# A change to a kernel

A Trainium2 kernel in raw Bass. Each change is traced through the code before it is run; then its result is given, and at the end why.

## The inputs

From the reference program:

~~~python
kernel_name = 'mk_sandwich_d1_jaxref_r8_bd52fb'
_drawn_inputs = setup_inputs
def setup_inputs(seed: int=0):
    np.random.seed(seed)
    _w = jnp.asarray
    def _L0_attn_setup():
        import jax, jax.numpy as jnp
        import numpy as np
        B, S, E, H = (2, 256, 256, 16)
        NOPE, ROPE, VD = (128, 64, 128)
        QH = NOPE + ROPE
        LORA = 64
        ROPE_THETA = 10000.0
        EPS = 1e-06
        def _rope(xp, cos, sin):
            d2 = xp.shape[-1] // 2
            x1, x2 = (xp[..., :d2], xp[..., d2:])
            return jnp.concatenate([x1 * cos - x2 * sin, x2 * cos + x1 * sin], axis=-1)
        key = jax.random.key(seed)
        ks = jax.random.split(key, 5)
        sd = lambda n: 1.0 / np.sqrt(n)
        return {'x': jax.random.normal(ks[0], (B, S, E), jnp.float32), 'wq': jax.random.normal(ks[1], (E, H * QH), jnp.float32) * sd(E), 'wkv_a': jax.random.normal(ks[2], (E, LORA + ROPE), jnp.float32) * sd(E), 'wkv_b': jax.random.normal(ks[3], (LORA, H * (NOPE + VD)), jnp.float32) * sd(LORA), 'wo': jax.random.normal(ks[4], (H * VD, E), jnp.float32) * sd(H * VD), 'kv_norm_scale': jnp.ones((LORA,), jnp.float32)}
    _L0_attn_in = _L0_attn_setup()
    def _L0_ffn_setup():
        import jax, jax.numpy as jnp
        import numpy as np
        B, S, H = (1, 128, 256)
        F = 128
        E = 16
        K = 2
        NS = 1
        ROUTE_SCALE = 1.0
        key = jax.random.key(seed)
        ks = jax.random.split(key, 8)
        def w(k, shape, fan_in):
            return jax.random.normal(k, shape, jnp.float32) * fan_in ** (-0.5)
        return {'hidden_states': jax.random.normal(ks[0], (B, S, H), jnp.float32), 'gate_w': w(ks[1], (H, E), H), 'expert_bias': jnp.zeros((E,), jnp.float32), 'shared_gate_w': w(ks[2], (H, F * NS), H), 'shared_up_w': w(ks[3], (H, F * NS), H), 'shared_down_w': w(ks[4], (F * NS, H), F * NS), 'experts_gate_up': w(ks[5], (E, H, 2 * F), H), 'experts_down': w(ks[6], (E, F, H), F)}
    _L0_ffn_in = _L0_ffn_setup()
    _d = {'L0_attn_x': _L0_attn_in['x'], 'L0_attn_wq': _L0_attn_in['wq'], 'L0_attn_wkv_a': _L0_attn_in['wkv_a'], 'L0_attn_wkv_b': _L0_attn_in['wkv_b'], 'L0_attn_wo': _L0_attn_in['wo'], 'L0_attn_kv_norm_scale': _L0_attn_in['kv_norm_scale'], 'L0_ffn_gate_w': _L0_ffn_in['gate_w'], 'L0_ffn_expert_bias': _L0_ffn_in['expert_bias'], 'L0_ffn_shared_gate_w': _L0_ffn_in['shared_gate_w'], 'L0_ffn_shared_up_w': _L0_ffn_in['shared_up_w'], 'L0_ffn_shared_down_w': _L0_ffn_in['shared_down_w'], 'L0_ffn_experts_gate_up': _L0_ffn_in['experts_gate_up'], 'L0_ffn_experts_down': _L0_ffn_in['experts_down']}
    _x0 = _d['L0_attn_x']
    _d['L0_attn_x'] = jax.random.normal(jax.random.fold_in(jax.random.key(seed), 1), (1, 2048, 256), dtype=_x0.dtype)
    del _x0
    return _d
def setup_inputs(seed=0):
    import zlib
    import numpy as np
    out = dict(_drawn_inputs(seed))
    spreads = {'L0_attn_kv_norm_scale': (1.0, 0.2), 'L0_ffn_expert_bias': (0.0, 0.1)}
    factors = {}
    for name, (base, spread) in spreads.items():
        noise = np.random.default_rng([zlib.crc32(name.encode()), seed]).standard_normal(out[name].shape)
        drawn = base * np.exp(spread * noise) if base else spread * noise
        out[name] = jnp.asarray(drawn.astype(out[name].dtype))
    for name, factor in factors.items():
        out[name] = (out[name] * factor).astype(out[name].dtype)
    return out
~~~

## The kernel

This version passes the check below. Parts that the changes do not touch are left out, as marked.

~~~python
from contextlib import ExitStack
import concourse.bass as bass
from concourse import mybir
F32 = mybir.dt.float32
F16 = mybir.dt.float16
BF16 = mybir.dt.bfloat16
U32 = mybir.dt.uint32
ALU = mybir.AluOpType
ACT = mybir.ActivationFunctionType
AX = mybir.AxisListType
P = 128
S, E = 2048, 256
NT = S // P
KE = E // P
H, NOPE, ROPE, VD, LORA = 16, 128, 64, 128, 64
QH = NOPE + ROPE
DK = LORA + ROPE
NP = H // 2
CQ = 512
NC = S // CQ
TC = CQ // P
HG = 4
NG = H // HG
# ... lines 24 to 26 left out
TOPK = 2
MT = (TOPK * S + NE * (P - 1)) // P + 1
GT = NT + MT
XR = 4
SM_SCALE = float(QH) ** -0.5
LN_EPS, RMS_EPS = 1e-5, 1e-6
WS = 64.0
RAW = KE * 2 * F + E
LAG = 2
# ... lines 36 to 41 stand in the diff
C_BLK = C_SEL + 32
C_IOTA = C_BLK
C_TOK = C_IOTA + NE
C_ROW = C_TOK + NT
C_TILE = C_ROW + 2
C_END = C_TILE + MT
C_TAB = C_END
def attention_moe(nc, x, wq, wkv_a, wkv_b, wo, kv_scale, gate_w, bias, sh_gate, sh_up, sh_down,
                  ex_gu, ex_down, c32_d, c16_d, out):
    with ExitStack() as ctx:
        def sb(name, shape, dt=F32):
            return ctx.enter_context(nc.sbuf_tensor(name, shape, dt))
        def sem(name):
            return ctx.enter_context(nc.semaphore(name))
        c32 = sb("c32", [P, C_END])
# ... lines 57 to 73 left out
        var = sb("var", [P, NT])
        std = sb("std", [P, NT])
# ... lines 76 to 79 left out
        mrow = sb("mrow", [P, 2, TC], BF16)
# ... lines 81 to 100 left out
        A = sb("A", [P, 8192])
        B = sb("B", [P, 4096])
        C = sb("C", [P, 4096])
        D = sb("D", [P, 4096])
        wq_raw = A[:, 0:KE * H * QH].rearrange("p (k h c) -> p k h c", k=KE, h=H)
# ... lines 106 to 115 left out
        xs = B[:, :].rearrange("p (t e) -> p t e", t=NT)
# ... lines 117 to 128 left out
        ysb3, x13 = (B[:, i * TC * E:(i + 1) * TC * E].rearrange("p (t e) -> p t e", t=TC) for i in (2, 3))
        xn3 = [D[:, i * CQ:(i + 1) * CQ] for i in range(2)]
        yb, xb = (t[:, 0:TC * E].rearrange("p (t e) -> p t e", t=TC) for t in tails)
        xnb = [t[:, TC * E:TC * E + CQ] for t in tails]
# ... lines 133 to 139 stand in the diff
        wo_raw = D[:, 0:4096].rearrange("p (h e) -> p h e", h=H)
        Pacc = D[:, 0:2048].rearrange("p (r s q) -> p r s q", r=2, s=2)
        minus_m = D[:, 2048:4096].rearrange("p (r s q) -> p r s q", r=2, s=2)
# ... lines 143 to 155 left out
        identb, mask_qk, mask_kq, negident, zerob, before, onesb = (c16[:, i * P:(i + 1) * P] for i in range(7))
        xn2_d = nc.dram_tensor("xn2_rows", (S, E), F32, kind="Internal").ap()
        x1_d = nc.dram_tensor("x1_rows", (S, E), F32, kind="Internal").ap()
        res_d = nc.dram_tensor("results", (GT * P, E), F32, kind="Internal").ap()
# ... lines 160 to 166 stand in the diff
        kva_ready, kva_done = map(sem, ("kva_ready", "kva_done"))
        kfin_ready, kt_ready, kh_done, kl_done = map(sem, ("kfin_ready", "kt_ready", "kh_done", "kl_done"))
        wt_ready, wt_done, wf_ready, wfh_done, wfl_done = map(sem, (
            "wt_ready", "wt_done", "wf_ready", "wfh_done", "wfl_done"))
        small_hi, small_lo, pe_hi, pe_lo = map(sem, ("small_hi", "small_lo", "pe_hi", "pe_lo"))
        dve_seq = sem("dve_seq")
        qb_ready, lat_hi, lat_lo, x_free, rot_done, rot_hi, rot_lo = map(sem, (
            "qb_ready", "lat_hi", "lat_lo", "x_free", "rot_done", "rot_hi", "rot_lo"))
        tab_in = [sem(f"tab_in_{g}") for g in range(NC)]
        q_moved = [sem(f"q_moved_{i}") for i in range(12)]
        mx_ready, mx_free, m_ready, primed, seeded = map(sem, (
            "mx_ready", "mx_free", "m_ready", "primed", "seeded"))
        wide_ready, wide_done = map(sem, ("wide_ready", "wide_done"))
        st_ready, exp_done, pv_done, sum_done, l_done, o_free = map(sem, (
            "st_ready", "exp_done", "pv_done", "sum_done", "l_done", "o_free"))
        raw_gu_in = [sem(f"raw_gu_in_{r}") for r in range(2)]
        raw_dn_in = [sem(f"raw_dn_in_{r}") for r in range(2)]
        shared_in, raw_hi, raw_lo = map(sem, ("shared_in", "raw_hi", "raw_lo"))
        den_read, log_out = sem("den_read"), sem("log_out")
        den_ready, t1_ready, on_ready, t2_ready, ont_ready, mo_ready, ysb_ready = map(sem, (
# ... lines 187 to 194 left out
        xg_in = [sem(f"xg_in_{r}") for r in range(XR)]
        res_out = [sem(f"res_out_{r}") for r in range(XR)]
        ex_ready, exh_done, exl_done, gu_ready, silu_done, h_ready, ht_ready, hh_done, hl_done, dn_done, yo_ready = map(
            sem, ("ex_ready", "exh_done", "exl_done", "gu_ready", "silu_done", "h_ready", "ht_ready", "hh_done",
                  "hl_done", "dn_done", "yo_ready"))
        own_in = [sem(f"own_in_{g}") for g in range(NC)]
        got_in = [sem(f"got_in_{k}") for k in range(len(OUT_PARTS))]
        shift_ready, normed, out_ready, out_done = map(sem, ("shift_ready", "normed", "out_ready", "out_done"))
# ... lines 203 to 210 left out
        def spread_slots(qc, p):
            nq = qc + (p == NP - 1)
            first = units(nq) // 2 + 3 - (nq > qc == 0) * 2
            if Q_IN_LOOP(qc):
                first = max(first, 15)
# ... lines 216 to 227 stand in the diff
                return QT_A[:, h, w]
# ... lines 229 to 234 stand in the diff
            return 3 * tiles_of(qc) - 3
# ... lines 236 to 262 left out
        def rope_raw(k, x):
            return wq_raw[:, k, :, NOPE + HR * x:NOPE + HR * (x + 1)].rearrange("p (g h) c -> p g h c", h=HG)
        block = ctx.enter_context(nc.Block())
        @block.sync
        def _(sp):
# ... lines 268 to 275 stand in the diff
                         ).then_inc(map_zero, 16)
            sp.wait_ge(kfin_ready, 1)
            sp.dma_start(tab_c, rope_d[:, :, 0:CQ]).then_inc(tab_in[0], 16)
            sp.wait_ge(wf_ready, H)
            sp.dma_start(tab_d, rope_d[:, :, CQ:2 * CQ]).then_inc(tab_in[1], 16)
# ... lines 281 to 288 stand in the diff
            def move_rot(G, i):
                sp.wait_ge(rot_lo, 2 * G + i + 1)
                rows = slice(LORA + HR * i, LORA + HR * (i + 1))
                for s in range(HG):
                    h = G % NG * HG + s
                    sp.dma_start(qt(G // NG, h, slice(0, 2))[rows],
                                 stage_of(G, 2 + i)[HR * s:HR * (s + 1)]).then_inc(moved(G, 2 + i)[0], 16)
            def move_half(G, i):
                sp.wait_ge(rot_lo, 2 * G + i + 1)
                for x in range(2):
                    rows = slice(LORA + HR * x, LORA + HR * (x + 1))
                    for s in range(HG):
                        h = G % NG * HG + s
                        st = stage_of(G, 2 + i)[HR * s:HR * (s + 1)].rearrange("p w (x q) -> p w x q", x=2)
                        sp.dma_start(qt(G // NG, h, slice(0, 2))[rows][:, :, i * CQ // 2:(i + 1) * CQ // 2],
                                     st[:, :, x]).then_inc(moved(G, 2 + i)[0], 16)
# ... lines 305 to 319 left out
            def rows_of(qc, lnt, x1):
                tiles = slice(qc * TC, (qc + 1) * TC)
# ... lines 322 to 377 left out
            for g in range(NC):
                tiles = slice(g * TC, (g + 1) * TC)
# ... lines 380 to 395 left out
        def _(pool):
            def add_up(qc, p, half):
# ... lines 398 to 401 left out
                for kt in range(1, KT):
# ... lines 403 to 409 left out
                    else:
                        pool.wait_ge(sum_done, CR_SUM + n0 + kt)
# ... lines 412 to 426 stand in the diff
                    out=dst, out_offset=None, in_=rows,
                    in_offset=bass.IndirectOffsetOnAxis(ap=index, axis=0)).then_inc(done, 16)
            pool.wait_ge(in_const, 32)
# ... lines 430 to 459 left out
            for (g, first, n), got in zip(OUT_PARTS, got_in):
                for j in range(first, n):
                    for k in range(TOPK):
# ... lines 463 to 486 stand in the diff
            for h in range(H + 1):
                if h < H:
# ... lines 489 to 491 left out
                    copy(wT[:, h % 2, :], ps[:, 4 + h % 2, 0:384]).then_inc(wt_done, 1)
                if h > 0:
                    g = h - 1
                    act.wait_ge(wf_ready, g + 1)
                    o = LORA * (g % 2)
                    copy(WO[o:o + LORA, g // 2, :], ps[o:o + LORA, 6 + g % 2, 128:384])
# ... lines 498 to 511 stand in the diff
            def seed(qc, p, kt):
                if kt >= tiles_of(qc):
                    p, kt = p + 1, kt - tiles_of(qc)
                if kt == 0:
                    act.wait_ge(wide_done, 2 * (qc * NP + p) + 2)
                c0, bk = max(kt - TC * qc, 0) * P, 2 * (kt % ST_RING)
                act.wait_ge(exp_done, CR_EXP - ST_RING + first_kt(qc) + p * tiles_of(qc) + kt + 1)
                copy(ps[:, bk:bk + 2, c0:], minus_m[:, p % 2, :, c0:]).then_inc(seeded, 1)
            def stage_free(G, slot):
                if G < 2 * NG:
                    if G > 1:
                        act.wait_ge(*moved(G - 2, slot))
                elif slot < 2:
                    act.wait_ge(*moved(G - 1, slot + 2))
                else:
                    act.wait_ge(*moved(G, slot - 2))
# ... lines 528 to 545 stand in the diff
                n0 = first_kt(qc) + p * KT
                cuts = (KT // 2, KT - 5)
                G = (qc + 1) * NG + p // 2
                for kt in range(KT):
                    n = n0 + kt
                    c0 = max(kt - TC * qc, 0) * P
# ... lines 552 to 559 stand in the diff
                        seed(qc, p, kt + ST_RING)
# ... lines 561 to 569 left out
                    if qc and p == 4 and kt == KT - 1:
                        logits_out(qc - 1, BK_M)
            def cut_expert(p, r):
                act.wait_ge(raw_gu_in[1 - r], (p + 1) * 16)
# ... lines 574 to 580 stand in the diff
                copy(xn2_of(qc, 0)[:, k, :], ps[:, bank, :]).then_inc(x2h_done, 1)
            def logits_out(qc, bank):
                act.wait_ge(log_ready, qc + 1)
                copy(sgb[:, :, :].rearrange("p t e -> p (t e)"), ps[:, bank, 0:TC * NE], 1 / WS).then_inc(log_out, 1)
            def sigmoids(qc):
                act.wait_ge(log_out, qc + 1)
# ... lines 587 to 596 stand in the diff
            for qc in range(NC):
# ... lines 598 to 612 stand in the diff
                    scores_to_probs(qc, p)
# ... lines 614 to 626 left out
                for j in range(TC):
# ... lines 628 to 632 left out
                    copy((ysb3 if qc == NC - 1 else yb)[:, j, :], ps[:, j % 2, 0:E]).then_inc(ysb_ready, 1)
# ... lines 634 to 651 left out
            def result(n, r, turn):
                act.wait_ge(dn_done, CR + n + 1)
                act.wait_ge(res_out[r], 16 * (turn + 1))
                copy(yo[:, r, :], ps[:, 6 + r % 2, 0:E], 1 / WS).then_inc(yo_ready, 1)
# ... lines 656 to 670 left out
            for k in range(GT, GT + 3):
# ... lines 672 to 678 stand in the diff
                    t, acc = g * TC + j, parts_of(g, 0)[:, j]
                    ins = nc.scalar.activation(acc, acc, ACT.Identity, bias=shiftb[:, t:t + 1], scale=rstd[:, t:t + 1])
                ins.then_inc(normed, 1)
            for k, (g, first, n) in enumerate(OUT_PARTS):
                last_norm(k, g, first, n)
        @block.vector
        def _(dve):
# ... lines 686 to 705 left out
            dve.wait_ge(small_hi, 1)
# ... lines 707 to 718 stand in the diff
                link(ins)
# ... lines 720 to 729 stand in the diff
                V.tensor_scalar(xn[:, t % 2, :], xs[:, t, :], mv[:, t, 0:1], rstd[:, t:t + 1],
                                ALU.subtract, ALU.mult).then_inc(xn_ready, 1)
            normalise(0)
            normalise(1)
            for t in range(NT):
                dve.wait_ge(xh_done, t + 1)
                V.tensor_tensor(xnTl[:, :, t * P:(t + 1) * P],
                                ps[:, t % 2, 0:E].rearrange("p (k c) -> p k c", k=KE),
# ... lines 738 to 743 stand in the diff
            def latents(g):
                if g == 0:
                    link(V.tensor_tensor(kvtA, lat, lat, ALU.mult))
                    link(V.tensor_reduce(mv[:, :, 0], kvtA, AX.X, ALU.add))
# ... lines 748 to 757 left out
                if g == 5:
                    link(V.tensor_tensor(kvtB[:, :, HR:], kpe[:, :, 0:HR], sinT[:, :, HR:], ALU.mult))
                    V.tensor_tensor(kpe, kvtA, kvtB, ALU.add).then_inc(kfin_ready, 1)
            for g in range(H):
                dve.wait_ge(wfh_done, g + 1)
                V.scalar_tensor_tensor(
# ... lines 764 to 766 left out
                    op0=ALU.mult, op1=ALU.subtract).then_inc(wfl_done, 1)
                latents(g)
                if KT_AFTER < g <= KT_AFTER + NT // TC:
                    b = g - KT_AFTER - 1
                    dve.wait_ge(kh_done, b + 1)
                    V.tensor_tensor(KTl[:, b * CQ:(b + 1) * CQ], ps[:, b, :], KTh[:, b * CQ:(b + 1) * CQ],
                                    ALU.subtract).then_inc(kl_done, 1)
                if g == PE_AFTER:
                    dve.wait_ge(pe_hi, 4)
                    for k in range(KE):
                        for x in range(2):
                            V.scalar_tensor_tensor(
                                out=rope_cols(WQl, k, x), in0=rope_raw(k, x), scalar=WS, in1=rope_cols(WQh, k, x),
                                op0=ALU.mult, op1=ALU.subtract).then_inc(pe_lo, 1)
            dve.wait_ge(wf_ready, H)
# ... lines 782 to 807 stand in the diff
                tab = table_of(G // NG)
                one, two = ps[:, BK_M, 0:CQ // 2], ps[:, BK_M, CQ // 2:]
# ... lines 810 to 816 left out
                if part == 1 and i < 2:
                    V.tensor_tensor(one, ra, one, ALU.subtract)
                    link(V.tensor_tensor(two, two, tab[:, 0, half], ALU.mult))
                    V.tensor_tensor(two, rc, two, ALU.add).then_inc(rot_done, 1)
                if part == 4 and i < 2:
                    st = stage_of(G, 2 + i)
                    dve.wait_ge(rot_hi, 2 * G + i + 1)
                    V.tensor_tensor(st[:, 1], ps[:, BK_M, :], st[:, 0], ALU.subtract).then_inc(rot_lo, 1)
            def maxima(qc, p, j):
                U = units(qc)
                n0 = first_unit(qc) + p * U
                s, i4, kc = j // (U // 2), j % (U // 2) // (qc + 1), j % (qc + 1)
                w = CQ if kc < qc else P * (i4 + 1)
                dve.wait_ge(mx_ready, n0 + j + 1)
                V.tensor_reduce(mxp[:, s, i4, kc:kc + 1], ps[:, BK_X + j % MX_RING, 0:w], AX.X,
                                ALU.max).then_inc(mx_free, 1)
                if j % (U // 2) == U // 2 - 1:
                    dve.wait_ge(mx_free, CR_MX + n0 + (s + 1) * U // 2)
                    used = 2 * (qc * NP + p) + s - 1
                    if used > 0:
                        dve.wait_ge(wide_ready, used)
# ... lines 838 to 844 stand in the diff
                ahead = nq < NC
# ... lines 846 to 914 left out
            def choose(qc, part):
                tiles = slice(qc * TC, (qc + 1) * TC)
# ... lines 917 to 937 left out
            def shares(qc, part):
                tiles = slice(qc * TC, (qc + 1) * TC)
# ... lines 940 to 952 left out
            def places(qc, part, bank):
                tiles = slice(qc * TC, (qc + 1) * TC)
# ... lines 955 to 966 left out
                if part == 3:
                    for k in range(TOPK):
                        ins = V.tensor_tensor(scr_p[:, k], pick[:, k, tiles, :], place[:, :, :], ALU.mult)
                    link(ins)
                    for k in range(TOPK):
                        ins = V.tensor_reduce(where[:, tiles, k], scr_p[:, k], AX.X, ALU.add)
# ... lines 973 to 988 stand in the diff
                    V.scalar_tensor_tensor(out=WEl[:, NE, :], in0=stage[:, 0, :], scalar=WS, in1=WEh[:, NE, :],
                                           op0=ALU.mult, op1=ALU.subtract).then_inc(raw_lo, 1)
# ... lines 991 to 1002 left out
                V.reciprocal(rL[:, :, :].rearrange("p h j -> p (h j)"), ps[:, BK_M, 0:H * TC]).then_inc(den_read, 1)
# ... lines 1004 to 1054 left out
            def result_rows():
# ... lines 1056 to 1064 left out
                moved = scr[:, 1700:1700 + NT * TOPK].rearrange("p (t k) -> p t k", k=TOPK)
# ... lines 1066 to 1111 left out
            def weighted(g, first, n):
# ... lines 1113 to 1127 left out
                V.scalar_tensor_tensor(out=shiftb[:, t0:t1], in0=mv[:, t0:t1, 0], scalar=-1.0, in1=rstd[:, t0:t1],
                                       op0=ALU.mult, op1=ALU.mult).then_inc(shift_ready, 1)
            def residual(k, g, first, n):
                dve.wait_ge(normed, k + 1)
                acc = parts_of(g, 0)
                V.tensor_tensor(acc[:, first:n], acc[:, first:n], parts_of(g, 1)[:, first:n],
                                ALU.add).then_inc(out_ready, 1)
            for k, (g, first, n) in enumerate(OUT_PARTS):
                if first == 0:
                    dve.wait_ge(own_in[g], 32)
                dve.wait_ge(got_in[k], 16 * (n - first) * TOPK)
# ... lines 1139 to 1143 left out
        def _(pe):
            T = nc.tensor
            def three(dst, ah, al, bh, bl, first=True, last=True):
# ... lines 1147 to 1153 stand in the diff
                    pe.wait_ge(xn_ready, t + 1)
                    if t >= 2:
# ... lines 1156 to 1159 left out
                if t > 0:
# ... lines 1161 to 1164 left out
                    for k in range(KE):
                        tok = slice(u * P, (u + 1) * P)
# ... lines 1167 to 1176 stand in the diff
                    b = 4 + h % 2
                    for k in range(KE):
                        T.transpose(ps[:, b, k * P:(k + 1) * P], wq_raw[:, k, h, 0:NOPE], ident)
# ... lines 1180 to 1200 left out
            def turn_xn2(qc, k, bank):
                pe.wait_ge(xn2_ready, (qc + 1) * TC)
                src = ysb3 if qc == NC - 1 else yb
# ... lines 1204 to 1227 left out
            def project_half(G, i):
                tok = slice(G // NG * CQ + i * CQ // 2, G // NG * CQ + (i + 1) * CQ // 2)
                for x in range(2):
                    cols = slice((G % NG * 4 + 2 + x) * P, (G % NG * 4 + 3 + x) * P)
                    for k in range(KE):
                        ins = three(ps[:, BK_M, x * CQ // 2:(x + 1) * CQ // 2], WQh[:, k, cols], WQl[:, k, cols],
                                    xnTh[:, k, tok], xnTl[:, k, tok], k == 0, k == KE - 1)
                ins.then_inc(qb_ready, 1)
            def group_in(G):
# ... lines 1237 to 1244 stand in the diff
                U = units(qc)
                if j == 0 and p % 2 == 0:
                    group_in(qc * NG + p // 2)
                s, i4, kc = j // (U // 2), j % (U // 2) // (qc + 1), j % (qc + 1)
                w = CQ if kc < qc else P * (i4 + 1)
                b = BK_X + j % MX_RING
                pe.wait_ge(mx_free, first_unit(qc) + p * U + j + 1)
                ins = T.matmul(ps[:, b, 0:w], qt(qc, 2 * p + s, 0)[:, i4 * P:(i4 + 1) * P],
                               KTh[:, kc * CQ:kc * CQ + w], start=True, stop=(kc < qc))
                if kc == qc:
                    ins = T.matmul(ps[:, b, w - P:w], identb, mask_qk, start=False, stop=True)
                ins.then_inc(mx_ready, 1)
            def spread(qc, p, s):
# ... lines 1258 to 1264 stand in the diff
                j = kt - TC * qc
                c0 = max(j, 0) * P
                keys = slice(kt * P, (kt + 1) * P)
                bk = 2 * (kt % ST_RING) + s
# ... lines 1269 to 1278 left out
            def values(qc, p, kt):
                KT = tiles_of(qc)
# ... lines 1281 to 1286 stand in the diff
                                   Pr[:, kt % P_RING, s, c0:], start=(kt == 0), stop=(kt == KT - 1))
                ins.then_inc(pv_done, 1)
            def pair(qc, p):
# ... lines 1290 to 1293 left out
                def between(slot):
# ... lines 1295 to 1297 left out
                    if nq < NC and slot in spreads:
                        s = spreads.index(slot)
                        if s == 0 and Q_IN_LOOP(qc):
                            pe.wait_ge(rot_lo if p % 2 else lat_lo, 2 * G + 2)
# ... lines 1302 to 1321 left out
                    if qc and 2 <= p <= 4 and slot == late(qc):
                        pe.wait_ge(wide_done, 2 * (nq * NP + np_) + 2)
# ... lines 1324 to 1337 left out
                between(3 * KT)
# ... lines 1339 to 1360 stand in the diff
                    pair(qc, p)
# ... lines 1362 to 1364 left out
                pe.wait_ge(wide_done, min(2 * (qc + 1) * NP + 2, 2 * NC * NP))
# ... lines 1366 to 1395 left out
                for j in range(TC):
# ... lines 1397 to 1403 left out
                    for n in range(NP):
                        ins = T.matmul(ps[:, j % 2, 0:E], OnT_of(qc)[:, j % 2, n, :], WO[:, n, :],
                                       start=(n == 0), stop=(n == NP - 1))
# ... lines 1407 to 1413 stand in the diff
            ranks(NC - 1, 6)
# ... lines 1415 to 1519 left out
~~~

## The check

Each version is built for the chip and then run in the instruction-level simulator with its race detector on. The run must end, and the outputs must be finite and agree with the reference within bounds. A version can fail by a data race, a semaphore race, a deadlock, NaN or inf, wrong values, a read of memory that it has not written, or a refusal by the build. The simulator fills memory that was never written with NaN and refuses most reads of bytes that still belong to an earlier tile. The race detector takes semaphore waits and drains, with what follows from them, as order. Queue order serves between TensorE's matmuls and transposes, except in the row-tile case below; on another engine it does not order a compute instruction's write after an earlier compute instruction's read, whatever the distance. It also counts as data races, when nothing orders them, two engines on one PSUM bank and 32-partition quadrant, reads included; two matmuls from different row tiles of one tiling mode into one bank and quadrant; and two Pool instructions in which different Q7 cores both read or both write the same 16 partitions, the cores being counted from each operand's start partition. A wait on an engine's compute instruction covers its earlier compute instructions. Most reads of SBUF or PSUM bytes last written under another tensor's name are refused, padding included.

## Change 1, to the kernel above

~~~diff
--- before.py
+++ after.py
@@ -36,6 +36,7 @@
 ST_RING, MX_RING, P_RING = 2, 2, 4
 KT_AFTER, PE_AFTER = 7, 12
 NEG = -1e30
+ROOTS = 2 + (NT - TC) // 2
 OUT_PARTS = [(g, j, j + TC // 2) for g in range(NC) for j in (0, TC // 2)]
 C_ID, C_COS, C_SIN = 0, P, P + NT * ROPE // 2
 C_SEL = C_SIN + NT * ROPE
@@ -133,7 +134,9 @@
         ra, rc = (t[:, TC * E + CQ:TC * E + CQ + CQ // 2] for t in tails)
         tab_c = c32[:, C_COS:C_COS + 2 * CQ].rearrange("p (w q) -> p w q", w=2)
         tab_d = D[:, 0:2 * CQ].rearrange("p (w q) -> p w q", w=2)
-        first_rot = B[:, :].rearrange("p (r i q) -> p r i q", r=2, i=4)
+        first_rot = [[m[:, a + i * CQ:a + (i + 1) * CQ] for m, a, i in where_] for where_ in (
+            [(B, 0, i) for i in range(4)], [(B, 4 * CQ, i) for i in range(4)],
+            [(D, 2 * CQ, 0), (D, 2 * CQ, 1), (D, 6 * CQ, 0), (D, 6 * CQ, 1)])]
         first_stg = C[:, :].bitcast(F16).rearrange("p (r w q) -> p r w q", r=8, w=2)
         wkvb_raw = C[:, :].rearrange("p (h c) -> p h c", h=H)
         OT = C[:, :]
@@ -160,7 +163,8 @@
         map_d = nc.dram_tensor("token_map", (NE * S, 1), F32, kind="Internal").ap()
         ps = ctx.enter_context(nc.psum_tensor("ps", [P, 8, 512], F32))
         BK_X, BK_O, BK_M = 4, 6, 7
-        in_const, in_wa, in_wq, in_wkvb, in_wo = map(sem, ("in_const", "in_wa", "in_wq", "in_wkvb", "in_wo"))
+        in_ident, in_const, in_wa = map(sem, ("in_ident", "in_const", "in_wa"))
+        in_wq, in_wkvb, in_wo = ([sem(f"{name}_{a}") for a in range(2)] for name in ("in_wq", "in_wkvb", "in_wo"))
         in_x = [sem(f"in_x_{g}") for g in range(NC)]
         var_ready, std_ready = map(sem, ("var_ready", "std_ready"))
         xn_ready, xt_ready, xh_done, xl_done = map(sem, ("xn_ready", "xt_ready", "xh_done", "xl_done"))
@@ -216,12 +220,16 @@
             return first, min(units(nq) + 2, 3 * tiles_of(qc))
         def sum_slot(qc, p):
             return min(units(qc + (p == NP - 1) if qc < NC - 1 else qc) + 3, 3 * tiles_of(qc) - 1)
+        def spread_bank(qc, p, s):
+            return BK_O if qc == p == 0 and s else BK_M
+        def first_units(G):
+            return [range(0), range(0, 3), range(3, 6), range(6, 8), range(0)][max(G - NG + 1, 0)]
         def Q_IN_LOOP(qc):
             return qc in (1, 2)
         HR = ROPE // 2
         def moved(G, slot):
             if G < 2 * NG:
-                return q_moved[G % 2 * 4 + slot], (G // 2 + 1) * (16 if slot < 2 else 64)
+                return q_moved[G % 2 * 4 + slot], (G // 2 + 1) * (32 if slot < 2 else 64)
             return q_moved[8 + slot], (G - 2 * NG + 1) * (32 if slot < 2 else 128)
         def qt(qc, h, w):
             if qc % 2:
@@ -229,6 +237,8 @@
             return QT_W[h // 8][:, h % 8, w]
         def stage_of(G, slot):
             return first_stg[:, G % 2 * 4 + slot] if G < 2 * NG else stg[:, slot % 2]
+        def rot_of(G):
+            return first_rot[(G + 1) % 3]
         def table_of(qc):
             return tab_d if qc == 1 else tab_c
         def late(qc):
@@ -268,8 +278,12 @@
             for g in range(NC):
                 tiles = slice(g * TC, (g + 1) * TC)
                 sp.dma_start(xs[:, tiles, :], x_tiles[:, tiles, :]).then_inc(in_x[g], 16)
-            sp.dma_start(wq_raw, wq.rearrange("(k p) (h c) -> p k h c", p=P, c=QH)).then_inc(in_wq, 16)
-            sp.dma_start(wo_raw, wo.rearrange("(h p) e -> p h e", p=P)).then_inc(in_wo, 16)
+            for a in range(2):
+                hs = slice(a * H // 2, (a + 1) * H // 2)
+                for k in range(KE):
+                    sp.dma_start(wq_raw[:, k, hs], wq[k * P:(k + 1) * P, :].rearrange("p (h c) -> p h c", c=QH)[:, hs]
+                                 ).then_inc(in_wq[a], 16)
+                sp.dma_start(wo_raw[:, hs], wo.rearrange("(h p) e -> p h e", p=P)[:, hs]).then_inc(in_wo[a], 16)
             sp.wait_ge(in_const, 32)
             sp.dma_start(map_d.rearrange("(p b c) o -> p b (c o)", p=P, c=P // 2),
                          zerob.bitcast(F32).unsqueeze(1).broadcast_to([P, NE * S // P // (P // 2), P // 2])
@@ -281,8 +295,6 @@
             def move_lat(G, i):
                 sp.wait_ge(lat_lo, 2 * G + i + 1)
                 for s in range(2):
-                    if s == 0 and G < 2 * NG:
-                        continue
                     h = G % NG * HG + 2 * i + s
                     sp.dma_start(qt(G // NG, h, slice(0, 2))[0:LORA],
                                  stage_of(G, i)[LORA * s:LORA * (s + 1)]).then_inc(moved(G, i)[0], 16)
@@ -412,15 +424,15 @@
                         nc.gpsimd.tensor_tensor(acc[:, :, c0:], acc[:, :, c0:], Pr[:, kt % P_RING, :, c0:],
                                                 ALU.add).then_inc(sum_done, 1)
             def rotated(G):
-                q = first_rot[:, G % 2]
+                q = rot_of(G)
                 pool.wait_ge(x_free, 2 * G + 2)
-                nc.gpsimd.tensor_tensor(q[:, 0], q[:, 0], q[:, 1], ALU.subtract).then_inc(rot_done, 1)
-                nc.gpsimd.tensor_tensor(q[:, 2], q[:, 2], q[:, 3], ALU.add).then_inc(rot_done, 1)
+                nc.gpsimd.tensor_tensor(q[0], q[0], q[1], ALU.subtract).then_inc(rot_done, 1)
+                nc.gpsimd.tensor_tensor(q[2], q[2], q[3], ALU.add).then_inc(rot_done, 1)
             def rotated_low(G):
                 for i in range(2):
                     st = stage_of(G, 2 + i)
                     pool.wait_ge(rot_hi, 2 * G + i + 1)
-                    nc.gpsimd.tensor_tensor(st[:, 1], first_rot[:, G % 2, 2 * i], st[:, 0],
+                    nc.gpsimd.tensor_tensor(st[:, 1], rot_of(G)[2 * i], st[:, 0],
                                             ALU.subtract).then_inc(rot_lo, 1)
             def gather(dst, rows, index, done):
                 nc.gpsimd.indirect_dma_start(
@@ -463,24 +475,32 @@
                         gather(parts_of(g, 2 + k)[:, j], res_d, res_i[:, g * TC + j, k:k + 1], got)
         @block.scalar
         def _(act):
+            act.dma_start(c32[:, 0:P], c32_d[:, 0:P]).then_inc(in_ident, 16)
             act.dma_start(wsm[:, :, 0:DK], wkv_a.rearrange("(k p) c -> p k c", p=P)).then_inc(in_wa, 16)
             act.dma_start(wsm[:, :, DK:], gate_w.rearrange("(k p) c -> p k c", p=P)).then_inc(in_wa, 16)
             act.dma_start(kvs[:, :], kv_scale.rearrange("(a c) -> a c", a=1).broadcast_to([P, LORA])).then_inc(in_wa, 16)
             act.dma_start(biasb[:, :], bias.rearrange("(a c) -> a c", a=1).broadcast_to([P, NE])).then_inc(in_wa, 16)
-            act.dma_start(c32[:, :], c32_d[:, 0:C_END]).then_inc(in_const, 16)
+            act.dma_start(c32[:, P:], c32_d[:, P:C_END]).then_inc(in_const, 16)
             act.dma_start(c16[:, :], c16_d.bitcast(BF16)).then_inc(in_const, 16)
-            act.dma_start(wkvb_raw[0:LORA], wkv_b.rearrange("c (h n) -> c h n", h=H)).then_inc(in_wkvb, 16)
+            for a in range(2):
+                hs = slice(a * H // 2, (a + 1) * H // 2)
+                act.dma_start(wkvb_raw[0:LORA, hs],
+                              wkv_b.rearrange("c (h n) -> c h n", h=H)[:, hs]).then_inc(in_wkvb[a], 16)
             def copy(dst, src, scale=1.0):
                 return nc.scalar.activation(dst, src, ACT.Copy, scale=scale)
             act.wait_ge(in_wa, 64)
             copy(wsmh[:, :, :], wsm[:, :, :], WS).then_inc(small_hi, 1)
-            act.wait_ge(var_ready, 1)
-            nc.scalar.activation(std[:, :], var[:, :], ACT.Sqrt).then_inc(std_ready, 1)
+            def first_root(k, tiles):
+                act.wait_ge(var_ready, k + 1)
+                nc.scalar.activation(std[:, tiles], var[:, tiles], ACT.Sqrt).then_inc(std_ready, 1)
+            first_root(0, slice(0, TC))
             for t in range(NT + 1):
                 if t < NT:
                     act.wait_ge(xt_ready, t + 1)
                     copy(xnTh[:, :, t * P:(t + 1) * P],
                          ps[:, t % 2, 0:E].rearrange("p (k c) -> p k c", k=KE)).then_inc(xh_done, 1)
+                if t % 2 and t + TC - 1 < NT:
+                    first_root((t + 1) // 2, slice(t + TC - 1, t + TC + 1))
                 if t > 0:
                     act.wait_ge(kva_ready, t)
                     copy(kv[:, t - 1, :], ps[:, 2 + (t - 1) % 2, 0:DK], 1 / WS).then_inc(kva_done, 1)
@@ -498,14 +518,15 @@
                     copy(WQh[:, :, lat_col(g):lat_col(g) + LORA],
                          ps[:, 6 + g % 2, 0:128].rearrange("p (k c) -> p k c", k=KE), WS).then_inc(wfh_done, 1)
                     if g == 1:
-                        act.wait_ge(var_ready, 2)
+                        act.wait_ge(var_ready, ROOTS)
                         nc.scalar.activation(std[:, :], var[:, :], ACT.Sqrt).then_inc(std_ready, 1)
                     if KT_AFTER < g <= KT_AFTER + NT // TC:
                         b = g - KT_AFTER - 1
                         act.wait_ge(kt_ready, b + 1)
                         copy(KTh[:, b * CQ:(b + 1) * CQ], ps[:, b, :]).then_inc(kh_done, 1)
                     if g == PE_AFTER:
-                        act.wait_ge(in_wq, 16)
+                        for a in range(2):
+                            act.wait_ge(in_wq[a], 16 * KE)
                         for k in range(KE):
                             for x in range(2):
                                 copy(rope_cols(WQh, k, x), rope_raw(k, x), WS).then_inc(pe_hi, 1)
@@ -528,18 +549,16 @@
             def lat_high(G, i, bank):
                 act.wait_ge(qb_ready, 4 * G + i + 1)
                 stage_free(G, i)
-                if G < 2 * NG:
-                    copy(qt(G // NG, G % NG * HG + 2 * i, 0)[0:LORA], ps[0:LORA, bank, :], 1 / WS)
-                    copy(stage_of(G, i)[LORA:, 0], ps[LORA:, bank, :], 1 / WS).then_inc(lat_hi, 1)
-                else:
-                    copy(stage_of(G, i)[:, 0], ps[:, bank, :], 1 / WS).then_inc(lat_hi, 1)
+                copy(stage_of(G, i)[:, 0], ps[:, bank, :], 1 / WS).then_inc(lat_hi, 1)
             def rot_high(G, i):
                 act.wait_ge(rot_done, 2 * G + i + 1)
                 stage_free(G, 2 + i)
-                src = first_rot[:, G % 2, 2 * i] if G < 2 * NG else ps[:, BK_M, :]
+                src = rot_of(G)[2 * i] if G < 2 * NG else ps[:, BK_M, :]
                 copy(stage_of(G, 2 + i)[:, 0], src).then_inc(rot_hi, 1)
             def values_out(qc, p):
                 act.wait_ge(pv_done, CR_PV + first_kt(qc) + (p + 1) * tiles_of(qc))
+                if qc == 0:
+                    act.wait_ge(*moved(2 * NG - 2 + p // 4, p % 4))
                 copy(OT[:, bass.ds(p * CQ, CQ)], ps[:, BK_O, :]).then_inc(o_free, 1)
             def scores_to_probs(qc, p):
                 KT = tiles_of(qc)
@@ -552,8 +571,12 @@
                     act.wait_ge(st_ready, n + 1)
                     act.wait_ge(pv_done, n + 1)
                     act.wait_ge(sum_done, n + 1)
+                    if qc == p == 0 and kt in (0, 2):
+                        act.wait_ge(rot_lo, 4 * NG - 4 + kt)
                     nc.scalar.activation(Pr[:, kt % P_RING, :, c0:], ps[:, 2 * (kt % ST_RING):2 * (kt % ST_RING) + 2, c0:],
                                          ACT.Exp, scale=SM_SCALE).then_inc(exp_done, 1)
+                    if qc == p == 0 and kt in (0, 1):
+                        rot_high(2 * NG - 1, kt)
                     if Q_IN_LOOP(qc) and p % 2 and kt in (1, 3):
                         rot_high(G, kt // 2)
                     if p < NP - 1 or kt < KT - ST_RING:
@@ -574,7 +597,7 @@
                 act.wait_ge(raw_dn_in[1 - r], (p + 1) * 16)
                 copy(WEh[:, 2 * p + r, :], stage[:, 1 - r, :], WS).then_inc(raw_hi, 1)
             def root(qc, j, r):
-                act.wait_ge(var_ready, 2 + (qc * TC + j) * 2 + r + 1)
+                act.wait_ge(var_ready, ROOTS + (qc * TC + j) * 2 + r + 1)
                 nc.scalar.activation(std[:, j:j + 1], var[:, j:j + 1], ACT.Sqrt).then_inc(std_ready, 1)
             def xn2_high(qc, k, bank):
                 act.wait_ge(xt2_ready, qc * KE + k + 1)
@@ -587,10 +610,9 @@
                 nc.scalar.activation(sig[:, :, :], sgb[:, :, :], ACT.Sigmoid).then_inc(sig_ready, 1)
             act.wait_ge(pe_lo, 4)
             act.wait_ge(wfl_done, H)
-            for G in range(2 * NG + 1):
+            for G in range(2 * NG):
                 for i in range(2):
-                    if G < 2 * NG:
-                        lat_high(G, i, i)
+                    lat_high(G, i, i)
                 for i in range(2):
                     if G > 0:
                         rot_high(G - 1, i)
@@ -598,15 +620,11 @@
                 if qc == NC - 1:
                     act.wait_ge(shared_in, 80)
                     copy(WEh[:, NE, :], stage[:, 0, :], WS).then_inc(raw_hi, 1)
-                act.wait_ge(primed, qc + 1)
                 for kt in range(ST_RING):
+                    act.wait_ge(primed, 2 * qc + kt + 1)
                     seed(qc, 0, kt)
                 if qc:
                     root(qc - 1, TC - 1, 1)
-                else:
-                    for i in range(4):
-                        act.wait_ge(*moved(2 * NG - 2, i))
-                        act.wait_ge(*moved(2 * NG - 1, i))
                 for p in range(NP):
                     if qc == NC - 1 and p == NP // 2:
                         act.wait_ge(rows_out, 32 * qc)
@@ -672,7 +690,7 @@
                 step(k, k % XR, GT // XR, k)
             def last_norm(k, g, first, n):
                 tiles = slice(g * TC + first, g * TC + n)
-                act.wait_ge(var_ready, 2 + 2 * NT + k + 1)
+                act.wait_ge(var_ready, ROOTS + 2 * NT + k + 1)
                 nc.scalar.activation(std[:, tiles], var[:, tiles], ACT.Sqrt).then_inc(std_ready, 1)
                 act.wait_ge(shift_ready, k + 1)
                 for j in range(first, n):
@@ -707,12 +725,16 @@
             V.scalar_tensor_tensor(out=wsml[:, :, :], in0=wsm[:, :, :], scalar=WS, in1=wsmh[:, :, :],
                                    op0=ALU.mult, op1=ALU.subtract).then_inc(small_lo, 1)
             roots = [0]
-            def inv_std(n, eps, scale=1.0, src=None, first=0):
+            def variance(n, eps, scale=1.0, src=None, first=0):
                 src = mv[:, first:n, 1] if src is None else src
                 V.tensor_scalar(var[:, first:n], src, scale, eps, ALU.mult, ALU.add).then_inc(var_ready, 1)
+            def one_over(n, first=0):
                 roots[0] += 1
                 dve.wait_ge(std_ready, roots[0])
                 link(V.reciprocal(rstd[:, first:n], std[:, first:n]))
+            def inv_std(n, eps, scale=1.0, src=None, first=0):
+                variance(n, eps, scale, src, first)
+                one_over(n, first)
             def moments(src, n, first=0):
                 for t in range(first, n):
                     ins = V.bn_stats(st6[:, t, :], src[:, t, :])
@@ -720,10 +742,9 @@
                 for t in range(first, n):
                     ins = V.bn_aggr(mv[:, t, :], st6[:, t, :])
                 link(ins)
-            for g in range(NC):
-                dve.wait_ge(in_x[g], 16)
-                moments(xs, (g + 1) * TC, first=g * TC)
-            inv_std(NT, LN_EPS)
+            dve.wait_ge(in_x[0], 16)
+            moments(xs, TC)
+            inv_std(TC, LN_EPS)
             def normalise(t):
                 if t >= 2:
                     dve.wait_ge(xt_ready, t - 1)
@@ -738,6 +759,12 @@
                                 xnTh[:, :, t * P:(t + 1) * P], ALU.subtract).then_inc(xl_done, 1)
                 if t + 2 < NT:
                     normalise(t + 2)
+                if t % 2 == 0 and t + TC < NT:
+                    dve.wait_ge(in_x[t // TC + 1], 16)
+                    moments(xs, t + TC + 2, first=t + TC)
+                    variance(t + TC + 2, LN_EPS, first=t + TC)
+                if t % 2 and t + TC - 1 < NT:
+                    one_over(t + TC + 1, first=t + TC - 1)
             dve.wait_ge(kva_done, NT)
             dve.wait_ge(in_const, 32)
             lat, kpe = kv[:, :, 0:LORA], kv[:, :, LORA:DK]
@@ -782,26 +809,19 @@
             def lat_low(G, i, bank):
                 dve.wait_ge(lat_hi, 2 * G + i + 1)
                 st = stage_of(G, i)
-                if G < 2 * NG:
-                    q = qt(G // NG, G % NG * HG + 2 * i, slice(0, 2))
-                    V.scalar_tensor_tensor(out=q[0:LORA, 1], in0=ps[0:LORA, bank, :], scalar=1 / WS,
-                                           in1=q[0:LORA, 0], op0=ALU.mult, op1=ALU.subtract)
-                    V.scalar_tensor_tensor(out=st[LORA:, 1], in0=ps[LORA:, bank, :], scalar=1 / WS, in1=st[LORA:, 0],
-                                           op0=ALU.mult, op1=ALU.subtract).then_inc(lat_lo, 1)
-                else:
-                    V.scalar_tensor_tensor(out=st[:, 1], in0=ps[:, bank, :], scalar=1 / WS, in1=st[:, 0],
-                                           op0=ALU.mult, op1=ALU.subtract).then_inc(lat_lo, 1)
+                V.scalar_tensor_tensor(out=st[:, 1], in0=ps[:, bank, :], scalar=1 / WS, in1=st[:, 0],
+                                       op0=ALU.mult, op1=ALU.subtract).then_inc(lat_lo, 1)
             def first_turns(G):
-                tab, q = table_of(G // NG), first_rot[:, G % 2]
+                tab, q = table_of(G // NG), rot_of(G)
                 dve.wait_ge(tab_in[G // NG], 16)
-                if G >= 2:
-                    dve.wait_ge(rot_lo, 2 * G - 2)
+                if G >= 3:
+                    dve.wait_ge(rot_lo, 2 * G - 4)
                 dve.wait_ge(qb_ready, 4 * G + 3)
-                V.tensor_tensor(q[:, 0], ps[:, 2, :], tab[:, 0], ALU.mult)
-                V.tensor_tensor(q[:, 2], ps[:, 2, :], tab[:, 1], ALU.mult).then_inc(x_free, 1)
+                V.tensor_tensor(q[0], ps[:, 2, :], tab[:, 0], ALU.mult)
+                V.tensor_tensor(q[2], ps[:, 2, :], tab[:, 1], ALU.mult).then_inc(x_free, 1)
                 dve.wait_ge(qb_ready, 4 * G + 4)
-                V.tensor_tensor(q[:, 1], ps[:, 3, :], tab[:, 1], ALU.mult)
-                V.tensor_tensor(q[:, 3], ps[:, 3, :], tab[:, 0], ALU.mult).then_inc(x_free, 1)
+                V.tensor_tensor(q[1], ps[:, 3, :], tab[:, 1], ALU.mult)
+                V.tensor_tensor(q[3], ps[:, 3, :], tab[:, 0], ALU.mult).then_inc(x_free, 1)
             def turns(G, slot):
                 i, part = (slot - 3) // 7, (slot - 3) % 7
                 half = slice(i * CQ // 2, (i + 1) * CQ // 2)
@@ -838,7 +858,9 @@
                     V.tensor_reduce(mrow[:, s, :], mxp[:, s, :, 0:qc + 1], AX.X, ALU.max).then_inc(m_ready, 1)
             def widen(qc, p, s):
                 dve.wait_ge(wide_ready, 2 * (qc * NP + p) + s + 1)
-                V.tensor_copy(minus_m[:, p % 2, s, :], ps[:, BK_M, :]).then_inc(wide_done, 1)
+                if (qc, p) == (0, 1):
+                    dve.wait_ge(rot_lo, 4 * NG)
+                V.tensor_copy(minus_m[:, p % 2, s, :], ps[:, spread_bank(qc, p, s), :]).then_inc(wide_done, 1)
             def pair(qc, p):
                 KT = tiles_of(qc)
                 nq, np_ = (qc, p + 1) if p < NP - 1 else (qc + 1, 0)
@@ -973,16 +995,14 @@
                     link(ins)
                     V.tensor_copy(where_i[:, tiles, :], where[:, tiles, :]).then_inc(where_ready, 1)
             for G in range(2 * NG):
-                for i in range(2):
-                    lat_low(G, i, i)
+                lat_low(G, 0, 0)
+                if G == 2 * NG - 1:
+                    for s in range(2):
+                        widen(0, 0, s)
+                lat_low(G, 1, 1)
                 first_turns(G)
-                if G >= NG:
-                    j0 = 2 * (G - NG)
-                    for j in (j0, j0 + 1):
-                        maxima(0, 0, j)
-                    if G == NG + 3:
-                        widen(0, 0, 0)
-            widen(0, 0, 1)
+                for j in first_units(G):
+                    maxima(0, 0, j)
             for qc in range(NC):
                 if qc == NC - 1:
                     dve.wait_ge(raw_hi, 1)
@@ -1147,7 +1167,7 @@
                 T.matmul(dst, ah, bh, start=first, stop=False)
                 T.matmul(dst, ah, bl, start=False, stop=False)
                 return T.matmul(dst, al, bh, start=False, stop=last)
-            pe.wait_ge(in_const, 32)
+            pe.wait_ge(in_ident, 16)
             pe.wait_ge(small_lo, 1)
             for t in range(NT + 1):
                 if t < NT:
@@ -1167,10 +1187,12 @@
                         ins = three(ps[:, 2 + u % 2, 0:DK], xnTh[:, k, tok], xnTl[:, k, tok],
                                     wsmh[:, k, 0:DK], wsml[:, k, 0:DK], k == 0, k == KE - 1)
                     ins.then_inc(kva_ready, 1)
-            pe.wait_ge(in_wq, 16)
-            pe.wait_ge(in_wkvb, 16)
-            pe.wait_ge(in_wo, 16)
             for h in range(H + 1):
+                if h in (0, H // 2):
+                    a = 2 * h // H
+                    pe.wait_ge(in_wq[a], 16 * KE)
+                    pe.wait_ge(in_wkvb[a], 16)
+                    pe.wait_ge(in_wo[a], 16)
                 if h < H:
                     if h >= 2:
                         pe.wait_ge(wt_done, h - 1)
@@ -1237,8 +1259,8 @@
                 pe.wait_ge(lat_lo, 2 * G + 2)
                 for i in range(4):
                     pe.wait_ge(*moved(G, i))
-            def prime():
-                for b in range(2 * ST_RING):
+            def prime(r):
+                for b in (2 * r, 2 * r + 1):
                     ins = T.matmul(ps[:, b, :], zerob, c16[:, 0:CQ], start=True, stop=True)
                 ins.then_inc(primed, 1)
             def max_unit(qc, p, j):
@@ -1258,7 +1280,8 @@
                 k = 2 * (qc * NP + p) + s
                 pe.wait_ge(m_ready, k + 1)
                 for j in range(TC):
-                    ins = T.matmul(ps[:, BK_M, j * P:(j + 1) * P], mrow[:, s, j:j + 1].broadcast_to([P, P]),
+                    ins = T.matmul(ps[:, spread_bank(qc, p, s), j * P:(j + 1) * P],
+                                   mrow[:, s, j:j + 1].broadcast_to([P, P]),
                                    negident, start=True, stop=True)
                 ins.then_inc(wide_ready, 1)
             def scores(qc, p, kt, s):
@@ -1281,6 +1304,8 @@
                 c0 = max(kt - TC * qc, 0) * P
                 if kt == 0:
                     pe.wait_ge(o_free, qc * NP + p + 1)
+                    if qc == p == 0:
+                        pe.wait_ge(wide_done, 2)
                 pe.wait_ge(exp_done, CR_EXP + first_kt(qc) + p * KT + kt + 1)
                 for s in range(2):
                     ins = T.matmul(ps[LORA * s:LORA * (s + 1), BK_O, c0:], kv[:, kt, 0:LORA],
@@ -1339,22 +1364,21 @@
             pe.wait_ge(kl_done, NT // TC)
             pe.wait_ge(pe_lo, 4)
             pe.wait_ge(wfl_done, H)
+            pe.wait_ge(in_const, 32)
             for G in range(2 * NG):
                 for b in range(4):
                     if G:
                         pe.wait_ge(lat_lo if b < 2 else x_free, 2 * (G - 1) + b % 2 + 1)
                     project(G, b, b)
-                if G >= NG:
-                    j0 = 2 * (G - NG)
-                    for j in (j0, j0 + 1):
-                        max_unit(0, 0, j)
-                    if G == NG + 3:
-                        spread(0, 0, 0)
-            pe.wait_ge(wide_done, 1)
-            spread(0, 0, 1)
+                    if b == 0 and G == 2 * NG - 1:
+                        for s in range(2):
+                            spread(0, 0, s)
+                for j in first_units(G):
+                    max_unit(0, 0, j)
             pe.wait_ge(lat_lo, 4 * NG)
+            prime(0)
             pe.wait_ge(x_free, 4 * NG)
-            prime()
+            prime(1)
             for qc in range(NC):
                 KT = tiles_of(qc)
                 for p in range(NP):
@@ -1407,7 +1431,8 @@
                     ins.then_inc(mo_ready, 1)
                 if qc < NC - 1:
                     pe.wait_ge(ysb_ready, (qc + 1) * TC)
-                    prime()
+                    prime(0)
+                    prime(1)
             for k in range(KE):
                 turn_xn2(NC - 1, k, 4 + k)
             logits(NC - 1, 6)
~~~

### Trace

1. Hunks in order.
 - `ROOTS = 8`.
 - `first_rot` becomes three buffers of four [P,512] pieces in B and D.
 - `in_ident` is new, and `in_wq`, `in_wkvb` and `in_wo` split in two.
 - `spread_bank`, `first_units` and `rot_of` are new, and `moved` counts 32 for slots 0 and 1.
 - SP loads weights by halves, and `move_lat` also moves s=0.
 - Pool takes `rot_of`.
 - ACT: split constants, `first_root`, staged latents, new waits in `values_out` and `scores_to_probs`, `rot_high(7, ·)` moved into pair (0,0), `primed` per half.
 - DVE: split `inv_std`, moments in the loop, `lat_low`, `first_turns`, `widen`, and a new order for the first units.
 - PE: in_ident, halves, `prime(r)`, both spreads after `project(7,0,0)`.

2. Do the variance counts match? DVE issues one variance for tiles 0..3, then more at even t with t+4<16, so t=0,2,..,10: six. The total is 7. ACT runs `first_root(0)` and then odd t=1..11 with k=1..6: seven. The latents' root is the eighth, equal to `ROOTS`. For t=0 DVE computes var[4:6]. At t=1 ACT takes slice(4,6) and DVE runs `one_over(6, first=4)`. For t=10 they are tiles 14 and 15, with `in_x[3]` waited. `normalise(4)` is called at t=2, after that linked reciprocal. The counts agree.

3. Can that loop block? At t=1 ACT first copies xnTh, then waits var_ready 2, which DVE issued in its t=0 iteration. DVE's std_ready 2 follows. The later full write of var comes after DVE waited std_ready 7, and the full write of std comes after the linked reciprocal. No cycle and no overwrite.

4. Constants and weights. Columns 0..127 of c32 hold ident, under `in_ident` 16. The rest and c16 still give `in_const` 32. PE's printed early transposes take ident, and `wait_ge(in_const, 32)` precedes the c16 masks and zerob. Lines 1180 to 1200 are left out. DVE waits in_const before the latents, so anything behind kfin_ready inherits it. Each wq half has KE=2 DMAs, giving 32 = `16 * KE`. h=0 gives a=0 and h=8 gives a=1. ACT waits both halves before `rope_raw`, and DVE follows through pe_hi.

5. Rotation buffers: G=0 uses B[2048:4096], G=1 uses D[1024:2048] and D[3072:4096], G=2 uses B[0:2048], and G=3 reuses that of G=0. `rot_lo >= 2 * G - 4` at G=3 asks 2, exactly G=0's two. At G=7 it asks 10, the end of G=4. Pool's low subtraction follows ACT's rot_hi, so all readers are covered. wo_raw in D was consumed before `wf_ready` H, which DVE waits. tab_d holds D[0:1024], disjoint from the pieces.

6. Does G=7's piece in D meet Pacc or minus_m? `widen(0,0,s)` writes minus_m[:,0], D[2048:3072], disjoint. `widen(0,1,s)` writes D[3072:4096] and waits rot_lo 16. Pacc for p=0 is D[0:1024], the old tab_d. DVE's last table read gives x_free 16, which Pool awaited in `rotated(7)`. Pacc for p=1 is D[1024:2048]. Its inputs need exp(0,1), which needs a seed after wide_done 4, hence after widen(0,1) and rot_lo 16. That orders Pool's write after its own earlier read by semaphores.

7. Pr placement is left out. The waits fit four slots filling B: kt=0 waits rot_lo 4·4−4=12 (G=5, low half of B), kt=2 waits 14 (G=6, upper half). No printed line contradicts it.

8. Staging. Slot r of `first_stg` is C columns 512r..512r+511. `values_out(0,p)` writes OT at 512p. For p=0..3 it waits moved(6,p), r=p. For p=4..7 it waits moved(7,p-4), r=4+p-4=p. This replaces the removed block wait slot by slot. `move_lat` issues two DMAs of 16, so each G adds 32, matching `moved`. G+2's DMAs cannot start before `stage_free` saw G's 32, so increments do not mix. Staging rows 0..63 overlay wkvb_raw, whose readers finished before ACT's `wfl_done` H wait.

9. Spreads. Units 0..2, 3..5 and 6..7 run after G=4, 5, 6 on both PE and DVE, so m_ready is 2 before G=7. PE runs project(7,0), then the spreads into banks 7 and 6. DVE runs lat_low(7,0), then both widens. `project(7,1)` waits only lat_lo 14, so nothing cycles. Bank 6's next writer, values(0,0,0), waits wide_done 2. Bank 7's next spread waits m_ready 3, which DVE issues after both widens. The earlier users of banks 6 and 7 ended by wfl_done H, and the ACT copy into WO precedes wfh_done.

10. Priming. Banks 0 and 1 are primed after lat_lo 16 (ACT's reads precede it), banks 2 and 3 after x_free 16. Seeds wait 2·qc+1 and 2·qc+2. Later chunks call both primes, so qc=1 reaches 3 and 4, and qc=3 reaches 8.

11. Deadlock in pair (0,0)? exp 0 needs rot_lo 12 and exp 2 needs 14. Both come from rot_high(5) and rot_high(6), run in the ACT loop at G=6 and G=7. rot_high(7,0) and (7,1) follow exp 0 and 1, before DVE's widen(0,1) can matter. The first spread slot is 4+3=7, past the scores that exp 1 needs if a slot is a third of a key tile. Pool's rotated_low(7) then waits only on exp 1, inside the four Pr slots. SP's loop is left out, but its moves wait on increments that all arrive.

12. Operands: `rot_of` pieces are SBUF [P,512], legal for Pool, and `widen` copies one PSUM source to SBUF. The Trainium skill, in "PSUM — Partial Sum Buffer", asks for guarding by bank and quadrant, and step 9 meets that for bank 6. The riskiest new access is G=7's rotation data in D beside minus_m and Pacc, closed by `dve.wait_ge(rot_lo, 4 * NG)`. No fault was found, so the forecast is a pass, with some doubt from unseen Pool and SP loops.

Verdict before the run: it passes the check (chance of passing: 82 in 100).

### Result

The version passed the check. It also gave the right result on a Trainium2 chip.

## Why change 1 passed

A near version failed with a semaphore race:

~~~text
SemaphoreRace: PE (I-8518) waits for semaphore $103 in_wq >= 32, which can be met by SP (I-56) (incremented it to 16), SP (I-57) (incremented it to 32) and also by SP (I-59) (incremented it to 48), SP (I-60) (incremented it to 64): on hardware the wait may pass after either.
~~~

From that version to this one:

~~~diff
--- before.py
+++ after.py
@@ -164,6 +164,6 @@
         ps = ctx.enter_context(nc.psum_tensor("ps", [P, 8, 512], F32))
         BK_X, BK_O, BK_M = 4, 6, 7
-        in_ident, in_const, in_wa, in_wq, in_wkvb, in_wo = map(sem, (
-            "in_ident", "in_const", "in_wa", "in_wq", "in_wkvb", "in_wo"))
+        in_ident, in_const, in_wa = map(sem, ("in_ident", "in_const", "in_wa"))
+        in_wq, in_wkvb, in_wo = ([sem(f"{name}_{a}") for a in range(2)] for name in ("in_wq", "in_wkvb", "in_wo"))
         in_x = [sem(f"in_x_{g}") for g in range(NC)]
         var_ready, std_ready = map(sem, ("var_ready", "std_ready"))
@@ -283,6 +283,6 @@
                 for k in range(KE):
                     sp.dma_start(wq_raw[:, k, hs], wq[k * P:(k + 1) * P, :].rearrange("p (h c) -> p h c", c=QH)[:, hs]
-                                 ).then_inc(in_wq, 16)
-                sp.dma_start(wo_raw[:, hs], wo.rearrange("(h p) e -> p h e", p=P)[:, hs]).then_inc(in_wo, 16)
+                                 ).then_inc(in_wq[a], 16)
+                sp.dma_start(wo_raw[:, hs], wo.rearrange("(h p) e -> p h e", p=P)[:, hs]).then_inc(in_wo[a], 16)
             sp.wait_ge(in_const, 32)
             sp.dma_start(map_d.rearrange("(p b c) o -> p b (c o)", p=P, c=P // 2),
@@ -486,5 +486,5 @@
                 hs = slice(a * H // 2, (a + 1) * H // 2)
                 act.dma_start(wkvb_raw[0:LORA, hs],
-                              wkv_b.rearrange("c (h n) -> c h n", h=H)[:, hs]).then_inc(in_wkvb, 16)
+                              wkv_b.rearrange("c (h n) -> c h n", h=H)[:, hs]).then_inc(in_wkvb[a], 16)
             def copy(dst, src, scale=1.0):
                 return nc.scalar.activation(dst, src, ACT.Copy, scale=scale)
@@ -526,5 +526,6 @@
                         copy(KTh[:, b * CQ:(b + 1) * CQ], ps[:, b, :]).then_inc(kh_done, 1)
                     if g == PE_AFTER:
-                        act.wait_ge(in_wq, 64)
+                        for a in range(2):
+                            act.wait_ge(in_wq[a], 16 * KE)
                         for k in range(KE):
                             for x in range(2):
@@ -1189,7 +1190,8 @@
             for h in range(H + 1):
                 if h in (0, H // 2):
-                    pe.wait_ge(in_wq, 32 + 4 * h)
-                    pe.wait_ge(in_wkvb, 16 + 2 * h)
-                    pe.wait_ge(in_wo, 16 + 2 * h)
+                    a = 2 * h // H
+                    pe.wait_ge(in_wq[a], 16 * KE)
+                    pe.wait_ge(in_wkvb[a], 16)
+                    pe.wait_ge(in_wo[a], 16)
                 if h < H:
                     if h >= 2:
~~~

The easy place to break is the split of each weight load into halves that are in flight together. SP issues two `wq` DMAs per half, with no wait between the halves. PE waits once at `h` 0 and again at `h` 8. The line that keeps this right is `pe.wait_ge(in_wq[a], 16 * KE)` on a list of two semaphores: only half `a`'s two DMAs raise `in_wq[a]`, to 32, so reaching 32 means both have landed.

The near version put all four DMAs on one `in_wq`, and PE waited `32 + 4 * h`, which is 32 at `h` 0. The message says that this wait can be met by SP I-56 and I-57, and also by I-59 and I-60, the second half's pair. PE could then transpose first-half weights that had not arrived.

The deciding rule is in the message. The Trainium skill's "DMA: Bandwidth & Descriptors" gives the same ground: completion is not FIFO per issuing engine, each SDMA engine posts its own increments, and DMAs in flight that share a semaphore can fill each other's count. A wait for the full total of 64 would not have had this ambiguity. How the near version behaves on a chip is not run.

The trace in hindsight. The forecast was right. Step 4 came closest to the deciding place, and only partly: it counted "giving 32 = `16 * KE`" and the halves 0 and 1, which is correct, but never asked whether the second half's DMAs could meet the first half's wait, the risk that the separate semaphores remove. Step 7 rested on the left-out placement of `Pr`, and step 11 on the left-out SP loop and on a guess about what a slot means. The pass settles both for the simulator, and the chip run gave the right result. Step 12 named another access as riskiest, with sound reasons.

To carry over. When one DMA load is split into parts that are waited for separately while both are in flight, check that each partial wait reads a semaphore that only its own part's DMAs raise, apart from increments ordered after the wait or after those it counts; matching totals do not show this.
